# A change to a kernel

A Trainium2 kernel in raw Bass. Each change is traced through the code before it is run; then its result is given, and at the end why.

## The inputs

The reference program's inputs, by name, type and shape:

~~~text
dense_ctx: float32 [512, 16]
ids: int32 [512, 32]
tbl_0: float32 [125000, 64]
tbl_1: float32 [1000, 64]
tbl_2: float32 [12500, 64]
tbl_3: float32 [1000, 64]
tbl_4: float32 [1250, 64]
tbl_5: float32 [12500, 64]
tbl_6: float32 [12500, 64]
tbl_7: float32 [1000, 64]
tbl_8: float32 [12500, 64]
tbl_9: float32 [125000, 64]
tbl_10: float32 [1250, 64]
tbl_11: float32 [1250, 64]
tbl_12: float32 [12500, 64]
tbl_13: float32 [1250, 64]
tbl_14: float32 [1000, 64]
tbl_15: float32 [1000, 64]
tbl_16: float32 [1250, 64]
tbl_17: float32 [125000, 64]
tbl_18: float32 [12500, 64]
tbl_19: float32 [1000, 64]
tbl_20: float32 [1000, 64]
tbl_21: float32 [1250, 64]
tbl_22: float32 [1250, 64]
tbl_23: float32 [12500, 64]
tbl_24: float32 [12500, 64]
tbl_25: float32 [1250, 64]
tbl_26: float32 [1000, 64]
tbl_27: float32 [1000, 64]
tbl_28: float32 [1000, 64]
tbl_29: float32 [1000, 64]
tbl_30: float32 [1250, 64]
tbl_31: float32 [1000, 64]
W_top1: float32 [512, 512]
b_top1: float32 [512]
W_top2: float32 [512, 256]
b_top2: float32 [256]
W_top3: float32 [256, 1]
L0_rec_w: float32 [496, 64, 64]
~~~

## The kernel

This version passes the check below.

~~~python
from contextlib import ExitStack
import numpy as np
import concourse.bass as bass
from concourse import mybir
F32 = mybir.dt.float32
F32R = mybir.dt.float32r
I32 = mybir.dt.int32
U32 = mybir.dt.uint32
ALU = mybir.AluOpType
ACT = mybir.ActivationFunctionType
P = 128
FIELDS = 32
EMB = 64
BATCH = 512
BCH = BATCH // P
DENSE = 16
H1, H2 = 512, 256
N1, N2 = H1 // P, H2 // P
BLOCKS = []
for _x in range(1, FIELDS):
    _ms = list(range((_x + 1) // 2))
    if len(BLOCKS) % 2:
        _last = BLOCKS[-1][1]
        _ms.remove(_last)
        _ms.insert(0, _last)
    BLOCKS += [(_x, _m) for _m in _ms]
NB = len(BLOCKS)
QUADS = NB // 4
ZCH = QUADS // 16
CH = 16
WCH = NB // CH
WCOLS = CH * P
STEPS_PER_W = CH // 4
assert NB == 256 and ZCH * P == FIELDS * (FIELDS - 1) // 2 + DENSE
HALVED = 16
HB = BATCH // 2
PARTS = [(x, b, HB) for b in (0, HB) for x in range(HALVED)] + [(x, 0, BATCH) for x in range(HALVED, FIELDS)]
NP = len(PARTS)
NH = sum(x < HALVED for x, _ in BLOCKS)
STEPS = [(n, b, HB) for b in (0, HB) for n in range(0, NH, 4)] + [(n, 0, BATCH) for n in range(NH, NB, 4)]
assert NH == 64
def part_of(n, b):
    x = BLOCKS[n][0]
    return next(j for j, p in enumerate(PARTS) if p[:2] == (x, b))
FIRST, LAST = {}, {}
for _t, (_n, _b, _) in enumerate(STEPS):
    for _i in range(4):
        FIRST.setdefault(part_of(_n + _i, _b), _t)
        LAST[part_of(_n + _i, _b)] = _t
def splits(j):
    return sum(x > 0 for x, _, _ in PARTS[:j + 1])
def half(n):
    x, m = BLOCKS[n]
    return 2 * m + 1 == x
def z_row(n, r):
    q, c = divmod(n, 4)
    return (q // 16) * P + 32 * c + 2 * (q % 16) + r
ER = 10
XR = 4
RAWR = 3
WSR = 7
AHEAD = 2
L_AHEAD = 3
W_AFTER = [1, 3, 6]
H_START = 2
H_AHEAD = 2
L_DVE = 6
L_POOL_FROM = 33
PREP = {0: -1}
for _j in range(1, NP):
    PREP[_j] = max(-1, FIRST.get(_j, FIRST.get(_j + 1)) - AHEAD, LAST.get(_j - XR, -1), PREP[_j - 1])
    assert PREP[_j] < FIRST.get(_j, NB)
PREPS = {t: [j for j in range(NP) if PREP[j] == t] for t in range(-1, len(STEPS))}
W_FIRST = [min(t for t, s in enumerate(STEPS) if s[0] // CH == k) for k in range(WCH)]
W_LAST = [max(t for t, s in enumerate(STEPS) if s[0] // CH == k) for k in range(WCH)]
L_PIECES = {t: [] for t in range(-1, len(STEPS))}
for _i in range(STEPS_PER_W * (L_DVE - 1)):
    _k = 1 + _i // STEPS_PER_W
    L_PIECES[max(0, min(_i, W_FIRST[_k] - L_AHEAD))].append((_k, _i % STEPS_PER_W))
H_AT = [-1]
for _k in range(1, WCH):
    _t = min(t for t in L_PIECES if (_k, 0) in L_PIECES[t]) if _k < L_DVE else W_FIRST[_k] - 9
    H_AT.append(max(-1, _t - H_AHEAD, H_AT[-1], W_LAST[_k - WSR] + 1 if _k >= WSR else -1))
H_CHUNKS = {t: [k for k in range(WCH) if H_AT[k] == t] for t in range(-1, len(STEPS))}
Z_LAST = [max(t for t, s in enumerate(STEPS) if s[0] // 64 == c) for c in range(ZCH)]
L_POOL = {j: [] for j in range(NP)}
for _k in range(L_DVE, WCH):
    L_POOL[min(NP - 1, L_POOL_FROM + 2 * (_k - L_DVE))].append(_k)
def dlrm_tower(nc, tables, ids, w, dense, w1, b1, w2, b2, w3, ident, out):
    with ExitStack() as ctx:
        def sb(name, shape, dt=F32):
            return ctx.enter_context(nc.sbuf_tensor(name, shape, dt))
        def ps(name, shape):
            return ctx.enter_context(nc.psum_tensor(name, shape, F32))
        def sem(name):
            return ctx.enter_context(nc.semaphore(name))
        idx = sb("idx", [P, BCH, FIELDS], I32)
        identity = sb("identity", [P, P])
        emb = sb("emb", [P, ER, BCH, 2, EMB])
        eT = sb("eT", [P, FIELDS // 2, BATCH])
        xh = sb("xh", [P, XR, BATCH], F32R)
        xl = sb("xl", [P, XR, BATCH], F32R)
        raw = sb("raw", [P, RAWR, WCOLS])
        ws = sb("ws", [P, WSR, WCOLS], F32R)
        prod = sb("prod", [P, 2, 4, BATCH])
        select = sb("select", [P, 64])
        zT = sb("zT", [P, ZCH, BATCH])
        denseT = sb("denseT", [P, ZCH, BATCH])
        w1s = sb("w1s", [P, ZCH, H1])
        w2s = sb("w2s", [P, N1, H2])
        w3s = sb("w3s", [P, N2])
        b1s = sb("b1s", [P, N1])
        b2s = sb("b2s", [P, N2])
        h1 = prod[:, len(STEPS) % 2, :, :]
        h2 = sb("h2", [P, N2, BATCH])
        y = sb("y", [1, BATCH])
        pu = ps("pu", [P, 4, BATCH])
        pt = ps("pt", [P, 2, BATCH])
        pz = ps("pz", [P, 2, BATCH])
        s_idx = sem("idx_in")
        s_ident = sem("identity_in")
        s_emb = [sem(f"emb_in{j}") for j in range(NP)]
        s_raw = [sem(f"raw_in{i}") for i in range(RAWR)]
        s_dense = [sem(f"dense_in{c}") for c in range(ZCH)]
        s_mlp = sem("mlp_in")
        zeroed = sem("select_zeroed")
        selected = sem("select_ready")
        wh_ready = sem("w_high_ready")
        wl_dve = sem("w_low_by_vector")
        wl_pool = sem("w_low_by_gpsimd")
        e_twice = sem("e_twice")
        xt_ready = sem("transposed")
        xh_ready = sem("x_high_ready")
        et_ready = sem("eT_ready")
        xl_ready = sem("x_low_ready")
        u_ready = sem("u_ready")
        mult_done = sem("mult_done")
        sum_done = sem("sum_done")
        z_out = sem("z_in_sbuf")
        h1_ready = sem("h1_ready")
        h1_act = sem("h1_by_scalar")
        h1_dve = sem("h1_by_vector")
        h2_ready = sem("h2_ready")
        h2_act = sem("h2_by_scalar")
        h2_dve = sem("h2_by_vector")
        y_ready = sem("y_ready")
        y_out = sem("y_in_sbuf")
        stored = sem("stored")
        block = ctx.enter_context(nc.Block())
        def wl_wait(eng, k):
            if k < L_DVE:
                eng.wait_ge(wl_dve, k + 1)
            else:
                eng.wait_ge(wl_pool, k + 1 - L_DVE)
        def u_of(t, i):
            cols = STEPS[t][2]
            if cols == HB:
                return pu[:, (2 * t + i) % 4, :].rearrange("p (n b) -> p n b", n=2)
            return pu[:, 2 * i:2 * i + 2, :]
        def layer1(n):
            return pt[:, n, :] if n < 2 else pu[:, n, :]
        @block.sync
        def _(sp):
            sp.dma_start(idx[:], ids).then_inc(s_idx, 16)
            sp.dma_start(identity[:], ident).then_inc(s_ident, 16)
            for k in range(WCH):
                if 1 <= k <= RAWR:
                    sp.wait_ge(s_emb[W_AFTER[k - 1]], 16 * (HB // P))
                if k >= RAWR:
                    sp.wait_ge(wh_ready, k - RAWR + 1)
                    wl_wait(sp, k - RAWR)
                for h in range(2):
                    sp.dma_start(raw[EMB * h:EMB * (h + 1), k % RAWR, :],
                                 w[:, k * WCOLS:(k + 1) * WCOLS]).then_inc(s_raw[k % RAWR], 16)
                if k >= 4 and (k - 4) % 3 == 0 and (k - 4) // 3 < ZCH:
                    c = (k - 4) // 3
                    sp.dma_start(denseT[:, c, :], dense[:, c, :]).then_inc(s_dense[c], 16)
                if k >= WCH - ZCH:
                    c = k - (WCH - ZCH)
                    sp.dma_start(w1s[:, c, :], w1[:, c, :]).then_inc(s_mlp, 16)
            sp.dma_start(w2s[:], w2).then_inc(s_mlp, 16)
            sp.dma_start(w3s[:], w3).then_inc(s_mlp, 16)
            sp.dma_start(b1s[:], b1).then_inc(s_mlp, 16)
            sp.dma_start(b2s[:], b2).then_inc(s_mlp, 16)
            sp.wait_ge(y_out, 1)
            sp.dma_start(out, y[:]).then_inc(stored, 16)
            sp.wait_ge(stored, 16)
        def low_part(eng, k, a, b):
            high = ws[EMB:P, k % WSR, a:b]
            return eng.tensor_tensor(high, raw[EMB:P, k % RAWR, a:b], high.bitcast(F32), ALU.subtract)
        @block.gpsimd
        def _(pool):
            pool.wait_ge(s_idx, 16)
            landed = 0
            for j, (x, b, n) in enumerate(PARTS):
                if j >= ER:
                    pool.wait_ge(xt_ready, j - ER + 1)
                for c in range(b // P, (b + n) // P):
                    nc.gpsimd.indirect_dma_start(
                        out=emb[:, j % ER, c - b // P, 0, :], out_offset=None, in_=tables[x],
                        in_offset=bass.IndirectOffsetOnAxis(ap=idx[:, c, x:x + 1].bitcast(U32), axis=0),
                    ).then_inc(s_emb[j], 16)
                if L_POOL[j]:
                    for i in range(landed, j + 1):
                        pool.wait_ge(s_emb[i], 16 * (PARTS[i][2] // P))
                    landed = j + 1
                for k in L_POOL[j]:
                    pool.wait_ge(wh_ready, k + 1)
                    low_part(nc.gpsimd, k, 0, WCOLS).then_inc(wl_pool, 1)
                if L_POOL[j] and j < NP - 1:
                    pool.wait_ge(wl_pool, L_POOL[j][-1] - L_DVE + 1)
        @block.scalar
        def _(act):
            def split_w(k):
                act.wait_ge(s_raw[k % RAWR], 32 * (k // RAWR + 1))
                if k >= WSR:
                    act.wait_ge(u_ready, 2 * (W_LAST[k - WSR] + 1))
                nc.scalar.copy(ws[:, k % WSR, :], raw[:, k % RAWR, :]).then_inc(wh_ready, 1)
            def twice(j):
                n = PARTS[j][2] // P
                act.wait_ge(s_emb[j], 16 * n)
                nc.scalar.copy(emb[:, j % ER, 0:n, 1, :], emb[:, j % ER, 0:n, 0, :]).then_inc(e_twice, 1)
            def prepare(j):
                x, b, n = PARTS[j]
                act.wait_ge(xt_ready, j + 1)
                if x > 0:
                    if LAST.get(j - XR, -1) >= 0:
                        act.wait_ge(u_ready, 2 * (LAST[j - XR] + 1))
                    nc.scalar.copy(xh[:, j % XR, 0:n], pt[:, j % 2, 0:n]).then_inc(xh_ready, 1)
                h = slice(EMB * (x % 2), EMB * (x % 2) + EMB)
                nc.scalar.copy(eT[h, x // 2, b:b + n], pt[h, j % 2, 0:n]).then_inc(et_ready, 1)
            for t in range(-1, len(STEPS)):
                for k in H_CHUNKS[t]:
                    if t >= 0 or k == 0:
                        split_w(k)
                for j in PREPS[t]:
                    twice(j)
                    prepare(j)
                    if j == H_START:
                        for k in H_CHUNKS[-1][1:]:
                            split_w(k)
            act.wait_ge(s_mlp, (ZCH + 4) * 16)
            for n in range(0, N1, 2):
                act.wait_ge(h1_ready, n + 1)
                nc.scalar.activation(h1[:, n, :], layer1(n), ACT.Relu, bias=b1s[:, n:n + 1]).then_inc(h1_act, 1)
            for n in range(0, N2, 2):
                act.wait_ge(h2_ready, n + 1)
                nc.scalar.activation(h2[:, n, :], pu[:, n, :], ACT.Relu, bias=b2s[:, n:n + 1]).then_inc(h2_act, 1)
            act.wait_ge(y_ready, 1)
            nc.scalar.copy(y[:], pz[0:1, 0, :]).then_inc(y_out, 1)
        @block.vector
        def _(dve):
            nc.vector.memset(select[:], 0.0).then_inc(zeroed, 1)
            dve.wait_ge(zeroed, 1)
            nc.vector.memset(select[0:EMB, 30:31], 1.0).then_inc(selected, 1)
            nc.vector.memset(select[EMB:P, 31:32], 1.0).then_inc(selected, 1)
            def split_w(k, part, parts):
                dve.wait_ge(wh_ready, k + 1)
                n = WCOLS // parts
                i = low_part(nc.vector, k, part * n, (part + 1) * n)
                if part == parts - 1:
                    i.then_inc(wl_dve, 1)
            def prepare(j):
                n = PARTS[j][2]
                dve.wait_ge(xh_ready, splits(j))
                dve.wait_ge(et_ready, j + 1)
                nc.vector.tensor_tensor(xl[:, j % XR, 0:n], pt[:, j % 2, 0:n], xh[:, j % XR, 0:n].bitcast(F32),
                                        ALU.subtract).then_inc(xl_ready, 1)
            def multiply(t, i):
                n, b, cols = STEPS[t]
                n, pair = n + 2 * i, 2 * t + i
                (xa, ma), (xb, mb) = BLOCKS[n], BLOCKS[n + 1]
                dve.wait_ge(u_ready, pair + 1)
                dve.wait_ge(et_ready, part_of(n + 1, b) + 1)
                if t >= 2:
                    dve.wait_ge(sum_done, t - 1)
                if ma == mb:
                    e = eT[:, ma:ma + 1, b:b + cols].broadcast_to([P, 2, cols])
                else:
                    e = eT[:, ma:mb + 1:mb - ma, b:b + cols]
                nc.vector.tensor_tensor(prod[:, t % 2, 2 * i:2 * i + 2, 0:cols], u_of(t, i), e,
                                        ALU.mult).then_inc(mult_done, 1)
            def z_rows(c):
                dve.wait_ge(s_dense[c], 16)
                dve.wait_ge(sum_done, Z_LAST[c] + 1)
                nc.vector.tensor_tensor(zT[:, c, :], pz[:, c % 2, :], denseT[:, c, :],
                                        ALU.add).then_inc(z_out, 1)
            for j in PREPS[-1]:
                if j == 1:
                    split_w(0, 0, 1)
                if PARTS[j][0] > 0:
                    prepare(j)
            for t in range(len(STEPS)):
                multiply(t, 0)
                multiply(t, 1)
                for j in PREPS[t]:
                    if PARTS[j][0] > 0:
                        prepare(j)
                for k, i in L_PIECES[t]:
                    split_w(k, i, STEPS_PER_W)
                for c in range(ZCH - 1):
                    if t == Z_LAST[c] + 2:
                        z_rows(c)
            z_rows(ZCH - 1)
            for n in range(1, N1, 2):
                dve.wait_ge(h1_ready, n + 1)
                nc.vector.tensor_scalar(h1[:, n, :], layer1(n), b1s[:, n:n + 1], 0.0, ALU.add,
                                        ALU.max).then_inc(h1_dve, 1)
            for n in range(1, N2, 2):
                dve.wait_ge(h2_ready, n + 1)
                nc.vector.tensor_scalar(h2[:, n, :], pu[:, n, :], b2s[:, n:n + 1], 0.0, ALU.add,
                                        ALU.max).then_inc(h2_dve, 1)
        @block.tensor
        def _(pe):
            def transpose(j):
                pe.wait_ge(e_twice, j + 1)
                if j >= 2:
                    pe.wait_ge(et_ready, j - 1)
                    if splits(j - 2):
                        pe.wait_ge(xl_ready, splits(j - 2))
                for c in range(PARTS[j][2] // P):
                    i = nc.tensor.transpose(pt[:, j % 2, c * P:(c + 1) * P],
                                            emb[:, j % ER, c, :, :].rearrange("p t i -> p (t i)"), identity[:])
                i.then_inc(xt_ready, 1)
            def products(t):
                n0, b, cols = STEPS[t]
                if t in W_FIRST:
                    pe.wait_ge(wh_ready, n0 // CH + 1)
                    wl_wait(pe, n0 // CH)
                for i in range(2):
                    free = 2 * t + i + 1 - (4 if cols == HB else 2)
                    if free > 0:
                        pe.wait_ge(mult_done, free)
                    for a in range(2):
                        n = n0 + 2 * i + a
                        j = part_of(n, b)
                        if FIRST[j] == t:
                            pe.wait_ge(xh_ready, splits(j))
                            pe.wait_ge(xl_ready, splits(j))
                        k, at = n // CH, n % CH * P
                        weights = ws[:, k % WSR, at:at + P]
                        u = u_of(t, i)[:, a, :]
                        nc.tensor.matmul(u, weights, xh[:, j % XR, 0:cols], start=True, stop=False)
                        mm = nc.tensor.matmul(u, weights, xl[:, j % XR, 0:cols], start=False, stop=True)
                    mm.then_inc(u_ready, 1)
            def sums(t):
                n0, b, cols = STEPS[t]
                c, s = divmod(n0 // 4, 16)
                pe.wait_ge(mult_done, 2 * t + 2)
                if s == 0 and c >= 2:
                    pe.wait_ge(z_out, c - 1)
                for a in range(4):
                    k = EMB if half(n0 + a) else P
                    i = nc.tensor.matmul(pz[32 * a:32 * a + 32, c % 2, b:b + cols],
                                         select[0:k, 30 - 2 * s:62 - 2 * s],
                                         prod[0:k, t % 2, a, 0:cols], start=(s == 0), stop=(s == 15))
                i.then_inc(sum_done, 1)
            pe.wait_ge(s_ident, 16)
            pe.wait_ge(selected, 2)
            for j in PREPS[-1]:
                transpose(j)
            for t in range(len(STEPS)):
                products(t)
                for j in PREPS[t]:
                    transpose(j)
                if t >= 1:
                    sums(t - 1)
            def first_layer(n, chunks):
                for c in chunks:
                    i = nc.tensor.matmul(layer1(n), w1s[:, c, n * P:(n + 1) * P], zT[:, c, :],
                                         start=(c == 0), stop=(c == ZCH - 1))
                if c == ZCH - 1:
                    i.then_inc(h1_ready, 1)
            pe.wait_ge(s_mlp, (ZCH + 4) * 16)
            pe.wait_ge(z_out, ZCH - 1)
            pe.wait_ge(et_ready, NP)
            pe.wait_ge(xl_ready, splits(NP - 1))
            first_layer(0, range(ZCH - 1))
            first_layer(1, range(ZCH - 1))
            sums(len(STEPS) - 1)
            first_layer(2, range(ZCH - 1))
            pe.wait_ge(z_out, ZCH)
            for n in range(3):
                first_layer(n, [ZCH - 1])
            first_layer(3, range(ZCH))
            for c in range(N1):
                pe.wait_ge(h1_dve if c % 2 else h1_act, c // 2 + 1)
                for n in range(N2):
                    i = nc.tensor.matmul(pu[:, n, :], w2s[:, c, n * P:(n + 1) * P], h1[:, c, :],
                                         start=(c == 0), stop=(c == N1 - 1))
                    if c == N1 - 1:
                        i.then_inc(h2_ready, 1)
            for c in range(N2):
                pe.wait_ge(h2_dve if c % 2 else h2_act, c // 2 + 1)
                i = nc.tensor.matmul(pz[0:1, 0, :], w3s[:, c:c + 1], h2[:, c, :],
                                     start=(c == 0), stop=(c == N2 - 1))
            i.then_inc(y_ready, 1)
def kernel(**inputs):
    import concourse.bacc as bacc
    from concourse.bass_utils import run_bass_kernel_spmd
    w = np.asarray(inputs["L0_rec_w"])
    pair = {}
    for i in range(FIELDS - 1):
        for j in range(i + 1, FIELDS):
            pair[i, j] = len(pair)
    order = [pair[2 * m + (0 if half(n) else r), x] for n, (x, m) in enumerate(BLOCKS) for r in range(2)]
    w_blocks = np.ascontiguousarray(w[order].transpose(2, 0, 1).reshape(EMB, NB * P))
    rows = np.zeros(ZCH * P, np.int64)
    dense_rows = []
    for n, (x, m) in enumerate(BLOCKS):
        rows[z_row(n, 0)] = pair[2 * m, x]
        if half(n):
            rows[z_row(n, 1)] = len(pair) + len(dense_rows)
            dense_rows.append(z_row(n, 1))
        else:
            rows[z_row(n, 1)] = pair[2 * m + 1, x]
    w1 = np.asarray(inputs["W_top1"])[rows].reshape(ZCH, P, H1).transpose(1, 0, 2)
    dense = np.zeros((ZCH * P, BATCH), np.float32)
    dense[dense_rows] = np.asarray(inputs["dense_ctx"]).T
    dense = dense.reshape(ZCH, P, BATCH).transpose(1, 0, 2)
    arrays = {
        "ids": np.asarray(inputs["ids"]).reshape(BCH, P, FIELDS).transpose(1, 0, 2),
        "w": w_blocks,
        "dense": dense,
        "w1": w1,
        "b1": np.asarray(inputs["b_top1"]).reshape(N1, P).T,
        "w2": np.asarray(inputs["W_top2"]).reshape(N1, P, H2).transpose(1, 0, 2),
        "b2": np.asarray(inputs["b_top2"]).reshape(N2, P).T,
        "w3": np.asarray(inputs["W_top3"]).reshape(N2, P).T,
        "ident": np.eye(P, dtype=np.float32),
    }
    for f in range(FIELDS):
        arrays[f"tbl_{f}"] = np.asarray(inputs[f"tbl_{f}"])
    arrays = {f"in_{k}": np.ascontiguousarray(v) for k, v in arrays.items()}
    nc = bacc.Bacc("TRN2", target_bir_lowering=False, num_devices=1)
    aps = {k[3:]: nc.dram_tensor(k, v.shape, mybir.dt.from_np(v.dtype), kind="ExternalInput").ap()
           for k, v in arrays.items()}
    out = nc.dram_tensor("out_y", (BATCH, 1), F32, kind="ExternalOutput").ap()
    dlrm_tower(nc, [aps[f"tbl_{f}"] for f in range(FIELDS)], aps["ids"], aps["w"], aps["dense"],
               aps["w1"], aps["b1"], aps["w2"], aps["b2"], aps["w3"], aps["ident"],
               out.rearrange("b o -> o b"))
    r = run_bass_kernel_spmd(nc, [arrays], core_ids=[0])
    return r.results[0]["out_y"]
~~~

## The check

Each version is built for the chip and then run in the instruction-level simulator with its race detector on. The run must end, and the outputs must be finite and agree with the reference within bounds. A version can fail by a data race, a semaphore race, a deadlock, NaN or inf, wrong values, a read of memory that it has not written, or a refusal by the build. The simulator fills memory that was never written with NaN and refuses most reads of bytes that still belong to an earlier tile. The race detector takes semaphore waits and drains, with what follows from them, as order. Queue order serves between TensorE's matmuls and transposes, except in the row-tile case below; on another engine it does not order a compute instruction's write after an earlier compute instruction's read, whatever the distance. It also counts as data races, when nothing orders them, two engines on one PSUM bank and 32-partition quadrant, reads included; two matmuls from different row tiles of one tiling mode into one bank and quadrant; and two Pool instructions in which different Q7 cores both read or both write the same 16 partitions, the cores being counted from each operand's start partition. A wait on an engine's compute instruction covers its earlier compute instructions. Most reads of SBUF or PSUM bytes last written under another tensor's name are refused, padding included.

## Change 1, to the kernel above

~~~diff
--- before.py
+++ after.py
@@ -3,7 +3,6 @@
 import concourse.bass as bass
 from concourse import mybir
 F32 = mybir.dt.float32
-F32R = mybir.dt.float32r
 I32 = mybir.dt.int32
 U32 = mybir.dt.uint32
 ALU = mybir.AluOpType
@@ -16,76 +15,45 @@
 DENSE = 16
 H1, H2 = 512, 256
 N1, N2 = H1 // P, H2 // P
-BLOCKS = []
-for _x in range(1, FIELDS):
-    _ms = list(range((_x + 1) // 2))
-    if len(BLOCKS) % 2:
-        _last = BLOCKS[-1][1]
-        _ms.remove(_last)
-        _ms.insert(0, _last)
-    BLOCKS += [(_x, _m) for _m in _ms]
-NB = len(BLOCKS)
-QUADS = NB // 4
-ZCH = QUADS // 16
-CH = 16
-WCH = NB // CH
-WCOLS = CH * P
-STEPS_PER_W = CH // 4
-assert NB == 256 and ZCH * P == FIELDS * (FIELDS - 1) // 2 + DENSE
-HALVED = 16
-HB = BATCH // 2
-PARTS = [(x, b, HB) for b in (0, HB) for x in range(HALVED)] + [(x, 0, BATCH) for x in range(HALVED, FIELDS)]
-NP = len(PARTS)
-NH = sum(x < HALVED for x, _ in BLOCKS)
-STEPS = [(n, b, HB) for b in (0, HB) for n in range(0, NH, 4)] + [(n, 0, BATCH) for n in range(NH, NB, 4)]
-assert NH == 64
-def part_of(n, b):
-    x = BLOCKS[n][0]
-    return next(j for j, p in enumerate(PARTS) if p[:2] == (x, b))
-FIRST, LAST = {}, {}
-for _t, (_n, _b, _) in enumerate(STEPS):
-    for _i in range(4):
-        FIRST.setdefault(part_of(_n + _i, _b), _t)
-        LAST[part_of(_n + _i, _b)] = _t
-def splits(j):
-    return sum(x > 0 for x, _, _ in PARTS[:j + 1])
-def half(n):
-    x, m = BLOCKS[n]
-    return 2 * m + 1 == x
-def z_row(n, r):
-    q, c = divmod(n, 4)
-    return (q // 16) * P + 32 * c + 2 * (q % 16) + r
-ER = 10
-XR = 4
-RAWR = 3
-WSR = 7
-AHEAD = 2
-L_AHEAD = 3
-W_AFTER = [1, 3, 6]
-H_START = 2
-H_AHEAD = 2
-L_DVE = 6
-L_POOL_FROM = 33
-PREP = {0: -1}
-for _j in range(1, NP):
-    PREP[_j] = max(-1, FIRST.get(_j, FIRST.get(_j + 1)) - AHEAD, LAST.get(_j - XR, -1), PREP[_j - 1])
-    assert PREP[_j] < FIRST.get(_j, NB)
-PREPS = {t: [j for j in range(NP) if PREP[j] == t] for t in range(-1, len(STEPS))}
-W_FIRST = [min(t for t, s in enumerate(STEPS) if s[0] // CH == k) for k in range(WCH)]
-W_LAST = [max(t for t, s in enumerate(STEPS) if s[0] // CH == k) for k in range(WCH)]
-L_PIECES = {t: [] for t in range(-1, len(STEPS))}
-for _i in range(STEPS_PER_W * (L_DVE - 1)):
-    _k = 1 + _i // STEPS_PER_W
-    L_PIECES[max(0, min(_i, W_FIRST[_k] - L_AHEAD))].append((_k, _i % STEPS_PER_W))
-H_AT = [-1]
-for _k in range(1, WCH):
-    _t = min(t for t in L_PIECES if (_k, 0) in L_PIECES[t]) if _k < L_DVE else W_FIRST[_k] - 9
-    H_AT.append(max(-1, _t - H_AHEAD, H_AT[-1], W_LAST[_k - WSR] + 1 if _k >= WSR else -1))
-H_CHUNKS = {t: [k for k in range(WCH) if H_AT[k] == t] for t in range(-1, len(STEPS))}
-Z_LAST = [max(t for t, s in enumerate(STEPS) if s[0] // 64 == c) for c in range(ZCH)]
-L_POOL = {j: [] for j in range(NP)}
-for _k in range(L_DVE, WCH):
-    L_POOL[min(NP - 1, L_POOL_FROM + 2 * (_k - L_DVE))].append(_k)
+KP = FIELDS // 2
+QUADS = []
+for _k in range(KP):
+    QUADS += [(_k, _m, False) for _m in range(0, _k - 1, 2)]
+    if _k % 2:
+        QUADS.append((_k, _k - 1, True))
+NQ = len(QUADS)
+ZCH = NQ // 16
+HALVES = 2
+HB = BATCH // HALVES
+HC = HB // P
+STEPS = [(h, s) for h in range(HALVES) for s in range(NQ)]
+NS = len(STEPS)
+NG = HALVES * KP
+assert NQ == 64 and ZCH * P == FIELDS * (FIELDS - 1) // 2 + DENSE
+def blocks(s):
+    k, m, last = QUADS[s]
+    out = [(0, 0, (2 * m, 2 * k), (2 * m + 1, 2 * k)), (1, 0, (2 * m, 2 * k + 1), (2 * m + 1, 2 * k + 1))]
+    if last:
+        return out + [(0, 1, None, (2 * k, 2 * k + 1)), (1, 1, (2 * m, 2 * m + 1), None)]
+    return out + [(0, 1, (2 * m + 2, 2 * k), (2 * m + 3, 2 * k)),
+                  (1, 1, (2 * m + 2, 2 * k + 1), (2 * m + 3, 2 * k + 1))]
+def z_row(s, bank, slot, r):
+    return (s // 16) * P + 32 * (2 * bank + slot) + 2 * (s % 16) + r
+UR = 3
+PR = 4
+WCH = 16
+WQ = NQ // WCH
+W_EARLY = 3
+def mults(t):
+    return sum(2 if QUADS[s][2] else 1 for _, s in STEPS[:t + 1])
+FIRST = {}
+for _t, (_h, _s) in enumerate(STEPS):
+    for _k in {QUADS[_s][0], QUADS[_s][1]}:
+        FIRST.setdefault(_h * KP + _k, _t)
+TURN = {}
+for _g in range(NG):
+    TURN[_g] = max(-1, FIRST[_g] - (1 if _g <= KP // 2 else 2), TURN.get(_g - 1, -1))
+TURNS = {t: [g for g in range(NG) if TURN[g] == t] for t in range(-1, NS)}
 def dlrm_tower(nc, tables, ids, w, dense, w1, b1, w2, b2, w3, ident, out):
     with ExitStack() as ctx:
         def sb(name, shape, dt=F32):
@@ -96,13 +64,10 @@
             return ctx.enter_context(nc.semaphore(name))
         idx = sb("idx", [P, BCH, FIELDS], I32)
         identity = sb("identity", [P, P])
-        emb = sb("emb", [P, ER, BCH, 2, EMB])
-        eT = sb("eT", [P, FIELDS // 2, BATCH])
-        xh = sb("xh", [P, XR, BATCH], F32R)
-        xl = sb("xl", [P, XR, BATCH], F32R)
-        raw = sb("raw", [P, RAWR, WCOLS])
-        ws = sb("ws", [P, WSR, WCOLS], F32R)
-        prod = sb("prod", [P, 2, 4, BATCH])
+        emb = sb("emb", [P, BCH, FIELDS, EMB])
+        eT = sb("eT", [P, KP, BATCH])
+        ws = sb("ws", [P, 2 * NQ, P])
+        prod = sb("prod", [P, PR, 2, 2, HB])
         select = sb("select", [P, 64])
         zT = sb("zT", [P, ZCH, BATCH])
         denseT = sb("denseT", [P, ZCH, BATCH])
@@ -111,290 +76,229 @@
         w3s = sb("w3s", [P, N2])
         b1s = sb("b1s", [P, N1])
         b2s = sb("b2s", [P, N2])
-        h1 = prod[:, len(STEPS) % 2, :, :]
-        h2 = sb("h2", [P, N2, BATCH])
+        h1 = sb("h1", [P, N1, HB])
+        h2 = sb("h2", [P, N2, HB])
         y = sb("y", [1, BATCH])
-        pu = ps("pu", [P, 4, BATCH])
-        pt = ps("pt", [P, 2, BATCH])
-        pz = ps("pz", [P, 2, BATCH])
+        pu = ps("pu", [P, UR, 2, 2, HB])
+        pt = ps("pt", [P, 2 * HB])
+        pz = ps("pz", [P, 2 * HB])
         s_idx = sem("idx_in")
         s_ident = sem("identity_in")
-        s_emb = [sem(f"emb_in{j}") for j in range(NP)]
-        s_raw = [sem(f"raw_in{i}") for i in range(RAWR)]
-        s_dense = [sem(f"dense_in{c}") for c in range(ZCH)]
+        s_emb = [sem(f"emb_in{g}") for g in range(NG)]
+        s_w = [sem(f"w_in{i}") for i in range(WCH)]
+        s_dense = sem("dense_in")
         s_mlp = sem("mlp_in")
         zeroed = sem("select_zeroed")
         selected = sem("select_ready")
-        wh_ready = sem("w_high_ready")
-        wl_dve = sem("w_low_by_vector")
-        wl_pool = sem("w_low_by_gpsimd")
-        e_twice = sem("e_twice")
         xt_ready = sem("transposed")
-        xh_ready = sem("x_high_ready")
         et_ready = sem("eT_ready")
-        xl_ready = sem("x_low_ready")
         u_ready = sem("u_ready")
         mult_done = sem("mult_done")
         sum_done = sem("sum_done")
         z_out = sem("z_in_sbuf")
         h1_ready = sem("h1_ready")
-        h1_act = sem("h1_by_scalar")
-        h1_dve = sem("h1_by_vector")
+        h1_act = sem("h1_in_sbuf")
         h2_ready = sem("h2_ready")
-        h2_act = sem("h2_by_scalar")
-        h2_dve = sem("h2_by_vector")
+        h2_act = sem("h2_in_sbuf")
         y_ready = sem("y_ready")
         y_out = sem("y_in_sbuf")
         stored = sem("stored")
         block = ctx.enter_context(nc.Block())
-        def wl_wait(eng, k):
-            if k < L_DVE:
-                eng.wait_ge(wl_dve, k + 1)
-            else:
-                eng.wait_ge(wl_pool, k + 1 - L_DVE)
-        def u_of(t, i):
-            cols = STEPS[t][2]
-            if cols == HB:
-                return pu[:, (2 * t + i) % 4, :].rearrange("p (n b) -> p n b", n=2)
-            return pu[:, 2 * i:2 * i + 2, :]
-        def layer1(n):
-            return pt[:, n, :] if n < 2 else pu[:, n, :]
+        def l1_out(h, n):
+            if h == 0 or n == 0:
+                return pt[:, 0:HB]
+            return pu[:, (NS + (n - 1) // 2) % UR, (n - 1) % 2, 0, :]
+        def l2_out(h, n):
+            if h == 0:
+                return pt[:, 0:HB]
+            return pu[:, (NS + 1 + n) % UR, 1 - n, 0, :]
+        def l3_out(h):
+            return pt[0:1, 0:HB] if h == 0 else pu[0:1, (NS + 2) % UR, 1, 0, :]
         @block.sync
         def _(sp):
             sp.dma_start(idx[:], ids).then_inc(s_idx, 16)
             sp.dma_start(identity[:], ident).then_inc(s_ident, 16)
-            for k in range(WCH):
-                if 1 <= k <= RAWR:
-                    sp.wait_ge(s_emb[W_AFTER[k - 1]], 16 * (HB // P))
-                if k >= RAWR:
-                    sp.wait_ge(wh_ready, k - RAWR + 1)
-                    wl_wait(sp, k - RAWR)
-                for h in range(2):
-                    sp.dma_start(raw[EMB * h:EMB * (h + 1), k % RAWR, :],
-                                 w[:, k * WCOLS:(k + 1) * WCOLS]).then_inc(s_raw[k % RAWR], 16)
-                if k >= 4 and (k - 4) % 3 == 0 and (k - 4) // 3 < ZCH:
-                    c = (k - 4) // 3
-                    sp.dma_start(denseT[:, c, :], dense[:, c, :]).then_inc(s_dense[c], 16)
-                if k >= WCH - ZCH:
-                    c = k - (WCH - ZCH)
-                    sp.dma_start(w1s[:, c, :], w1[:, c, :]).then_inc(s_mlp, 16)
+            for i in range(WCH):
+                if i >= W_EARLY:
+                    sp.wait_ge(s_emb[i - W_EARLY], 16 * 2 * HC)
+                sp.dma_start(ws[:, 2 * WQ * i:2 * WQ * (i + 1), :], w[:, 2 * WQ * i:2 * WQ * (i + 1), :]
+                             ).then_inc(s_w[i], 16)
+                if i == 5:
+                    sp.dma_start(denseT[:], dense).then_inc(s_dense, 16)
+            sp.dma_start(w1s[:], w1).then_inc(s_mlp, 16)
             sp.dma_start(w2s[:], w2).then_inc(s_mlp, 16)
             sp.dma_start(w3s[:], w3).then_inc(s_mlp, 16)
             sp.dma_start(b1s[:], b1).then_inc(s_mlp, 16)
             sp.dma_start(b2s[:], b2).then_inc(s_mlp, 16)
-            sp.wait_ge(y_out, 1)
+            sp.wait_ge(y_out, 2)
             sp.dma_start(out, y[:]).then_inc(stored, 16)
             sp.wait_ge(stored, 16)
-        def low_part(eng, k, a, b):
-            high = ws[EMB:P, k % WSR, a:b]
-            return eng.tensor_tensor(high, raw[EMB:P, k % RAWR, a:b], high.bitcast(F32), ALU.subtract)
         @block.gpsimd
         def _(pool):
             pool.wait_ge(s_idx, 16)
-            landed = 0
-            for j, (x, b, n) in enumerate(PARTS):
-                if j >= ER:
-                    pool.wait_ge(xt_ready, j - ER + 1)
-                for c in range(b // P, (b + n) // P):
-                    nc.gpsimd.indirect_dma_start(
-                        out=emb[:, j % ER, c - b // P, 0, :], out_offset=None, in_=tables[x],
-                        in_offset=bass.IndirectOffsetOnAxis(ap=idx[:, c, x:x + 1].bitcast(U32), axis=0),
-                    ).then_inc(s_emb[j], 16)
-                if L_POOL[j]:
-                    for i in range(landed, j + 1):
-                        pool.wait_ge(s_emb[i], 16 * (PARTS[i][2] // P))
-                    landed = j + 1
-                for k in L_POOL[j]:
-                    pool.wait_ge(wh_ready, k + 1)
-                    low_part(nc.gpsimd, k, 0, WCOLS).then_inc(wl_pool, 1)
-                if L_POOL[j] and j < NP - 1:
-                    pool.wait_ge(wl_pool, L_POOL[j][-1] - L_DVE + 1)
+            for g in range(NG):
+                h, k = divmod(g, KP)
+                for x in (2 * k, 2 * k + 1):
+                    for c in range(h * HC, (h + 1) * HC):
+                        nc.gpsimd.indirect_dma_start(
+                            out=emb[:, c, x, :], out_offset=None, in_=tables[x],
+                            in_offset=bass.IndirectOffsetOnAxis(ap=idx[:, c, x:x + 1].bitcast(U32), axis=0),
+                        ).then_inc(s_emb[g], 16)
         @block.scalar
         def _(act):
-            def split_w(k):
-                act.wait_ge(s_raw[k % RAWR], 32 * (k // RAWR + 1))
-                if k >= WSR:
-                    act.wait_ge(u_ready, 2 * (W_LAST[k - WSR] + 1))
-                nc.scalar.copy(ws[:, k % WSR, :], raw[:, k % RAWR, :]).then_inc(wh_ready, 1)
-            def twice(j):
-                n = PARTS[j][2] // P
-                act.wait_ge(s_emb[j], 16 * n)
-                nc.scalar.copy(emb[:, j % ER, 0:n, 1, :], emb[:, j % ER, 0:n, 0, :]).then_inc(e_twice, 1)
-            def prepare(j):
-                x, b, n = PARTS[j]
-                act.wait_ge(xt_ready, j + 1)
-                if x > 0:
-                    if LAST.get(j - XR, -1) >= 0:
-                        act.wait_ge(u_ready, 2 * (LAST[j - XR] + 1))
-                    nc.scalar.copy(xh[:, j % XR, 0:n], pt[:, j % 2, 0:n]).then_inc(xh_ready, 1)
-                h = slice(EMB * (x % 2), EMB * (x % 2) + EMB)
-                nc.scalar.copy(eT[h, x // 2, b:b + n], pt[h, j % 2, 0:n]).then_inc(et_ready, 1)
-            for t in range(-1, len(STEPS)):
-                for k in H_CHUNKS[t]:
-                    if t >= 0 or k == 0:
-                        split_w(k)
-                for j in PREPS[t]:
-                    twice(j)
-                    prepare(j)
-                    if j == H_START:
-                        for k in H_CHUNKS[-1][1:]:
-                            split_w(k)
-            act.wait_ge(s_mlp, (ZCH + 4) * 16)
-            for n in range(0, N1, 2):
-                act.wait_ge(h1_ready, n + 1)
-                nc.scalar.activation(h1[:, n, :], layer1(n), ACT.Relu, bias=b1s[:, n:n + 1]).then_inc(h1_act, 1)
-            for n in range(0, N2, 2):
-                act.wait_ge(h2_ready, n + 1)
-                nc.scalar.activation(h2[:, n, :], pu[:, n, :], ACT.Relu, bias=b2s[:, n:n + 1]).then_inc(h2_act, 1)
-            act.wait_ge(y_ready, 1)
-            nc.scalar.copy(y[:], pz[0:1, 0, :]).then_inc(y_out, 1)
+            for g in range(NG):
+                h, k = divmod(g, KP)
+                act.wait_ge(xt_ready, g + 1)
+                nc.scalar.copy(eT[:, k, h * HB:(h + 1) * HB], pt[:, 0:HB]).then_inc(et_ready, 1)
+            act.wait_ge(s_mlp, 16 * 5)
+            for h in range(HALVES):
+                for n in range(N1):
+                    act.wait_ge(h1_ready, h * N1 + n + 1)
+                    if h and n == 0:
+                        act.wait_ge(h2_ready, N2)
+                    nc.scalar.activation(h1[:, n, :], l1_out(h, n), ACT.Relu, bias=b1s[:, n:n + 1]).then_inc(h1_act, 1)
+                for n in range(N2):
+                    act.wait_ge(h2_ready, h * N2 + n + 1)
+                    if h and n == 0:
+                        act.wait_ge(y_ready, 1)
+                    nc.scalar.activation(h2[:, n, :], l2_out(h, n), ACT.Relu, bias=b2s[:, n:n + 1]).then_inc(h2_act, 1)
+                act.wait_ge(y_ready, h + 1)
+                nc.scalar.copy(y[:, h * HB:(h + 1) * HB], l3_out(h)).then_inc(y_out, 1)
         @block.vector
         def _(dve):
             nc.vector.memset(select[:], 0.0).then_inc(zeroed, 1)
             dve.wait_ge(zeroed, 1)
             nc.vector.memset(select[0:EMB, 30:31], 1.0).then_inc(selected, 1)
             nc.vector.memset(select[EMB:P, 31:32], 1.0).then_inc(selected, 1)
-            def split_w(k, part, parts):
-                dve.wait_ge(wh_ready, k + 1)
-                n = WCOLS // parts
-                i = low_part(nc.vector, k, part * n, (part + 1) * n)
-                if part == parts - 1:
-                    i.then_inc(wl_dve, 1)
-            def prepare(j):
-                n = PARTS[j][2]
-                dve.wait_ge(xh_ready, splits(j))
-                dve.wait_ge(et_ready, j + 1)
-                nc.vector.tensor_tensor(xl[:, j % XR, 0:n], pt[:, j % 2, 0:n], xh[:, j % XR, 0:n].bitcast(F32),
-                                        ALU.subtract).then_inc(xl_ready, 1)
-            def multiply(t, i):
-                n, b, cols = STEPS[t]
-                n, pair = n + 2 * i, 2 * t + i
-                (xa, ma), (xb, mb) = BLOCKS[n], BLOCKS[n + 1]
-                dve.wait_ge(u_ready, pair + 1)
-                dve.wait_ge(et_ready, part_of(n + 1, b) + 1)
-                if t >= 2:
-                    dve.wait_ge(sum_done, t - 1)
-                if ma == mb:
-                    e = eT[:, ma:ma + 1, b:b + cols].broadcast_to([P, 2, cols])
+            def multiply(t):
+                h, s = STEPS[t]
+                k, m, last = QUADS[s]
+                b = slice(h * HB, (h + 1) * HB)
+                dve.wait_ge(u_ready, t + 1)
+                dve.wait_ge(et_ready, h * KP + k + 1)
+                if t >= PR:
+                    dve.wait_ge(sum_done, t - PR + 1)
+                if last:
+                    nc.vector.tensor_tensor(prod[:, t % PR, 0, :, :], pu[:, t % UR, 0, :, :], eT[:, m:m + 2, b],
+                                            ALU.mult).then_inc(mult_done, 1)
+                    nc.vector.tensor_tensor(prod[:, t % PR, 1, :, :], pu[:, t % UR, 1, :, :],
+                                            eT[:, m:m + 1, b].broadcast_to([P, 2, HB]),
+                                            ALU.mult).then_inc(mult_done, 1)
                 else:
-                    e = eT[:, ma:mb + 1:mb - ma, b:b + cols]
-                nc.vector.tensor_tensor(prod[:, t % 2, 2 * i:2 * i + 2, 0:cols], u_of(t, i), e,
-                                        ALU.mult).then_inc(mult_done, 1)
-            def z_rows(c):
-                dve.wait_ge(s_dense[c], 16)
-                dve.wait_ge(sum_done, Z_LAST[c] + 1)
-                nc.vector.tensor_tensor(zT[:, c, :], pz[:, c % 2, :], denseT[:, c, :],
-                                        ALU.add).then_inc(z_out, 1)
-            for j in PREPS[-1]:
-                if j == 1:
-                    split_w(0, 0, 1)
-                if PARTS[j][0] > 0:
-                    prepare(j)
-            for t in range(len(STEPS)):
-                multiply(t, 0)
-                multiply(t, 1)
-                for j in PREPS[t]:
-                    if PARTS[j][0] > 0:
-                        prepare(j)
-                for k, i in L_PIECES[t]:
-                    split_w(k, i, STEPS_PER_W)
-                for c in range(ZCH - 1):
-                    if t == Z_LAST[c] + 2:
-                        z_rows(c)
-            z_rows(ZCH - 1)
-            for n in range(1, N1, 2):
-                dve.wait_ge(h1_ready, n + 1)
-                nc.vector.tensor_scalar(h1[:, n, :], layer1(n), b1s[:, n:n + 1], 0.0, ALU.add,
-                                        ALU.max).then_inc(h1_dve, 1)
-            for n in range(1, N2, 2):
-                dve.wait_ge(h2_ready, n + 1)
-                nc.vector.tensor_scalar(h2[:, n, :], pu[:, n, :], b2s[:, n:n + 1], 0.0, ALU.add,
-                                        ALU.max).then_inc(h2_dve, 1)
+                    e = eT[:, m:m + 2, b].rearrange("p (o s) b -> p o s b", o=1).broadcast_to([P, 2, 2, HB])
+                    nc.vector.tensor_tensor(prod[:, t % PR, :, :, :], pu[:, t % UR, :, :, :], e,
+                                            ALU.mult).then_inc(mult_done, 1)
+            def z_rows(h, c):
+                i = h * ZCH + c
+                b = slice(h * HB, (h + 1) * HB)
+                dve.wait_ge(s_dense, 16)
+                dve.wait_ge(sum_done, h * NQ + 16 * c + 16)
+                nc.vector.tensor_tensor(zT[:, c, b], pz[:, 0:HB], denseT[:, c, b], ALU.add).then_inc(z_out, 1)
+            for t in range(NS):
+                multiply(t)
+                if t >= 17 and t % 16 == 1:
+                    z_rows(*divmod(t // 16 - 1, ZCH))
+            z_rows(HALVES - 1, ZCH - 1)
         @block.tensor
         def _(pe):
-            def transpose(j):
-                pe.wait_ge(e_twice, j + 1)
-                if j >= 2:
-                    pe.wait_ge(et_ready, j - 1)
-                    if splits(j - 2):
-                        pe.wait_ge(xl_ready, splits(j - 2))
-                for c in range(PARTS[j][2] // P):
-                    i = nc.tensor.transpose(pt[:, j % 2, c * P:(c + 1) * P],
-                                            emb[:, j % ER, c, :, :].rearrange("p t i -> p (t i)"), identity[:])
+            def transpose(g):
+                h, k = divmod(g, KP)
+                pe.wait_ge(s_emb[g], 16 * 2 * HC)
+                if g >= 1:
+                    pe.wait_ge(et_ready, g)
+                for c in range(HC):
+                    i = nc.tensor.transpose(pt[:, c * P:(c + 1) * P],
+                                            emb[:, h * HC + c, 2 * k:2 * k + 2, :].rearrange("p f e -> p (f e)"),
+                                            identity[:])
                 i.then_inc(xt_ready, 1)
             def products(t):
-                n0, b, cols = STEPS[t]
-                if t in W_FIRST:
-                    pe.wait_ge(wh_ready, n0 // CH + 1)
-                    wl_wait(pe, n0 // CH)
-                for i in range(2):
-                    free = 2 * t + i + 1 - (4 if cols == HB else 2)
-                    if free > 0:
-                        pe.wait_ge(mult_done, free)
-                    for a in range(2):
-                        n = n0 + 2 * i + a
-                        j = part_of(n, b)
-                        if FIRST[j] == t:
-                            pe.wait_ge(xh_ready, splits(j))
-                            pe.wait_ge(xl_ready, splits(j))
-                        k, at = n // CH, n % CH * P
-                        weights = ws[:, k % WSR, at:at + P]
-                        u = u_of(t, i)[:, a, :]
-                        nc.tensor.matmul(u, weights, xh[:, j % XR, 0:cols], start=True, stop=False)
-                        mm = nc.tensor.matmul(u, weights, xl[:, j % XR, 0:cols], start=False, stop=True)
-                    mm.then_inc(u_ready, 1)
+                h, s = STEPS[t]
+                k, m, last = QUADS[s]
+                b = slice(h * HB, (h + 1) * HB)
+                if h == 0 and s % WQ == 0:
+                    pe.wait_ge(s_w[s // WQ], 16)
+                if FIRST[h * KP + k] == t:
+                    pe.wait_ge(et_ready, h * KP + k + 1)
+                if t >= UR:
+                    pe.wait_ge(mult_done, mults(t - UR))
+                for slot in range(2):
+                    for bank in range(2):
+                        e = (k if bank == 0 else m) if last and slot else k
+                        rows = slice(EMB * bank, EMB * (bank + 1))
+                        i = nc.tensor.matmul(pu[:, t % UR, bank, slot, :], ws[rows, 2 * s + slot, :], eT[rows, e, b],
+                                             start=True, stop=True)
+                i.then_inc(u_ready, 1)
             def sums(t):
-                n0, b, cols = STEPS[t]
-                c, s = divmod(n0 // 4, 16)
-                pe.wait_ge(mult_done, 2 * t + 2)
-                if s == 0 and c >= 2:
-                    pe.wait_ge(z_out, c - 1)
-                for a in range(4):
-                    k = EMB if half(n0 + a) else P
-                    i = nc.tensor.matmul(pz[32 * a:32 * a + 32, c % 2, b:b + cols],
-                                         select[0:k, 30 - 2 * s:62 - 2 * s],
-                                         prod[0:k, t % 2, a, 0:cols], start=(s == 0), stop=(s == 15))
+                h, s = STEPS[t]
+                zi, q = h * ZCH + s // 16, s % 16
+                pe.wait_ge(mult_done, mults(t))
+                if q == 0 and zi >= 1:
+                    pe.wait_ge(z_out, zi)
+                for bank in range(2):
+                    for slot in range(2):
+                        a = 2 * bank + slot
+                        i = nc.tensor.matmul(pz[32 * a:32 * a + 32, 0:HB], select[:, 30 - 2 * q:62 - 2 * q],
+                                             prod[:, t % PR, bank, slot, :], start=(q == 0), stop=(q == 15))
                 i.then_inc(sum_done, 1)
-            pe.wait_ge(s_ident, 16)
-            pe.wait_ge(selected, 2)
-            for j in PREPS[-1]:
-                transpose(j)
-            for t in range(len(STEPS)):
-                products(t)
-                for j in PREPS[t]:
-                    transpose(j)
-                if t >= 1:
-                    sums(t - 1)
-            def first_layer(n, chunks):
+            def layer1(h, n, chunks):
                 for c in chunks:
-                    i = nc.tensor.matmul(layer1(n), w1s[:, c, n * P:(n + 1) * P], zT[:, c, :],
+                    i = nc.tensor.matmul(l1_out(h, n), w1s[:, c, n * P:(n + 1) * P], zT[:, c, h * HB:(h + 1) * HB],
                                          start=(c == 0), stop=(c == ZCH - 1))
                 if c == ZCH - 1:
                     i.then_inc(h1_ready, 1)
-            pe.wait_ge(s_mlp, (ZCH + 4) * 16)
-            pe.wait_ge(z_out, ZCH - 1)
-            pe.wait_ge(et_ready, NP)
-            pe.wait_ge(xl_ready, splits(NP - 1))
-            first_layer(0, range(ZCH - 1))
-            first_layer(1, range(ZCH - 1))
-            sums(len(STEPS) - 1)
-            first_layer(2, range(ZCH - 1))
-            pe.wait_ge(z_out, ZCH)
-            for n in range(3):
-                first_layer(n, [ZCH - 1])
-            first_layer(3, range(ZCH))
-            for c in range(N1):
-                pe.wait_ge(h1_dve if c % 2 else h1_act, c // 2 + 1)
-                for n in range(N2):
-                    i = nc.tensor.matmul(pu[:, n, :], w2s[:, c, n * P:(n + 1) * P], h1[:, c, :],
+            def layer2(h, n):
+                for c in range(N1):
+                    pe.wait_ge(h1_act, h * N1 + c + 1)
+                    i = nc.tensor.matmul(l2_out(h, n), w2s[:, c, n * P:(n + 1) * P], h1[:, c, :],
                                          start=(c == 0), stop=(c == N1 - 1))
-                    if c == N1 - 1:
-                        i.then_inc(h2_ready, 1)
-            for c in range(N2):
-                pe.wait_ge(h2_dve if c % 2 else h2_act, c // 2 + 1)
-                i = nc.tensor.matmul(pz[0:1, 0, :], w3s[:, c:c + 1], h2[:, c, :],
-                                     start=(c == 0), stop=(c == N2 - 1))
-            i.then_inc(y_ready, 1)
+                i.then_inc(h2_ready, 1)
+            def layer3(h):
+                for c in range(N2):
+                    pe.wait_ge(h2_act, h * N2 + c + 1)
+                    i = nc.tensor.matmul(l3_out(h), w3s[:, c:c + 1], h2[:, c, :], start=(c == 0), stop=(c == N2 - 1))
+                i.then_inc(y_ready, 1)
+            pe.wait_ge(s_ident, 16)
+            pe.wait_ge(selected, 2)
+            for g in TURNS[-1]:
+                transpose(g)
+            mlp_at = TURN[NG - 1] + 2
+            for t in range(NS):
+                products(t)
+                for g in TURNS[t]:
+                    transpose(g)
+                if t % 2 and t >= 3:
+                    sums(t - 3)
+                    sums(t - 2)
+                n = t - mlp_at
+                if n == 0:
+                    pe.wait_ge(s_mlp, 16 * 5)
+                    pe.wait_ge(z_out, ZCH)
+                    pe.wait_ge(et_ready, NG)
+                if 0 <= n < N1:
+                    if n >= 1:
+                        pe.wait_ge(h1_act, n)
+                    layer1(0, n, range(ZCH))
+                elif N1 <= n < N1 + N2:
+                    pe.wait_ge(h1_act, N1)
+                    if n > N1:
+                        pe.wait_ge(h2_act, n - N1)
+                    layer2(0, n - N1)
+                elif n == N1 + N2:
+                    pe.wait_ge(h2_act, N2)
+                    layer3(0)
+            sums(NS - 2)
+            pe.wait_ge(z_out, HALVES * ZCH - 1)
+            pe.wait_ge(mult_done, mults(NS - 1))
+            pe.wait_ge(y_out, 1)
+            for n in range(N1):
+                layer1(1, n, range(ZCH - 1))
+            sums(NS - 1)
+            pe.wait_ge(z_out, HALVES * ZCH)
+            for n in range(N1):
+                layer1(1, n, [ZCH - 1])
+            for n in range(N2):
+                layer2(1, n)
+            layer3(1)
 def kernel(**inputs):
     import concourse.bacc as bacc
     from concourse.bass_utils import run_bass_kernel_spmd
@@ -403,17 +307,22 @@
     for i in range(FIELDS - 1):
         for j in range(i + 1, FIELDS):
             pair[i, j] = len(pair)
-    order = [pair[2 * m + (0 if half(n) else r), x] for n, (x, m) in enumerate(BLOCKS) for r in range(2)]
-    w_blocks = np.ascontiguousarray(w[order].transpose(2, 0, 1).reshape(EMB, NB * P))
+    w_blocks = np.zeros((P, 2 * NQ, P), np.float32)
     rows = np.zeros(ZCH * P, np.int64)
     dense_rows = []
-    for n, (x, m) in enumerate(BLOCKS):
-        rows[z_row(n, 0)] = pair[2 * m, x]
-        if half(n):
-            rows[z_row(n, 1)] = len(pair) + len(dense_rows)
-            dense_rows.append(z_row(n, 1))
-        else:
-            rows[z_row(n, 1)] = pair[2 * m + 1, x]
+    for s in range(NQ):
+        k, m, last = QUADS[s]
+        for bank, slot, *halves in blocks(s):
+            for r, fields in enumerate(halves):
+                if fields is None:
+                    rows[z_row(s, bank, slot, r)] = len(pair) + len(dense_rows)
+                    dense_rows.append(z_row(s, bank, slot, r))
+                    continue
+                block = w[pair[fields]]
+                if not (last and slot and bank == 0):
+                    block = block.T
+                w_blocks[EMB * bank:EMB * (bank + 1), 2 * s + slot, EMB * r:EMB * (r + 1)] = block
+                rows[z_row(s, bank, slot, r)] = pair[fields]
     w1 = np.asarray(inputs["W_top1"])[rows].reshape(ZCH, P, H1).transpose(1, 0, 2)
     dense = np.zeros((ZCH * P, BATCH), np.float32)
     dense[dense_rows] = np.asarray(inputs["dense_ctx"]).T
~~~

### Trace

**Step 1. Hunks in order.**
- F32R goes. The tables become `QUADS` (k, m, last), `STEPS` (half, quad), `FIRST`, `TURN`, `mults`.
- Buffers: `emb` holds every field and `ws` is fully resident [128,128,128]. `prod` has 4 slots, `h1` is separate, and `xh`, `xl`, `raw` go.
- PSUM: `pu` [P,3,2,2,256], `pt` and `pz` one 512-column tensor each.
- Semaphores: `s_emb` per g, `s_w` per chunk, one `s_dense`; the split-related ones go.
- Queues: sync loads 16 chunks. gpsimd only gathers. ACT copies transposes and runs all MLP activations. DVE multiplies and adds dense. PE uses K=64 products in two row tiles, and the MLP runs per half.
- Host: `w_blocks` is rebuilt with zero halves, and `rows` and `dense_rows` follow `blocks`.

**Step 2. Space.** `pu` is 3·2·2·256·4 = 12288 B, six banks; with `pt` and `pz` that makes eight, exactly full. SBUF: emb 32768, eT 32768, ws 65536, prod 16384, zT+denseT+w1s 24576, w2s+h1 8192, h2+y 4096, small ones about 1.3 KB. The total is about 185.6 KB, well under 208 KiB.

**Step 3. Tables.** QUADS holds k/2 quads for even k and (k+1)/2 for odd: 28+36 = 64. First quad index per k: 1→0, 2→1, 3→2, 4→4, 8→16, 9→20, 15→56. TURN: g=0,1→-1, g=2→0, g=3→1, g=8→15, g=9→18, g=15→54, g=16,17→62, g=31→118. Each TURN is below its FIRST, so each transpose is issued before its product.

**Step 4. Do row tiles meet in one bank?** `pu[:, t % UR, bank, slot, :]` with `rows = slice(EMB * bank, ...)`: each (slot, bank) pair of 512 columns is exactly 2 KiB. Row tile 0 writes only bank 0 of a slot and row tile 64 only bank 1. Both `ws` and `eT` start at the same partition. The second column slot's `start=True` clears bits after a one-matmul group, which loses nothing. `u_ready` sits on the last matmul; the Trainium skill's TensorE page says matmuls complete in program order, and the check lets a wait cover earlier ones. Rows closed.

**Step 5. Algebra.** Slot 0, bank 0 moves field 2k against transposed blocks of (2m,2k), (2m+1,2k) and is multiplied by eT[m]: correct. For last, (0,1): moving eT[0:64,k] is field 2k, the block is untransposed, the output is in rows 64–127, multiplied by eT[m+1]=eT[k], whose upper half is field 2k+1. For last, (1,1): moving eT[64:128,m] is field 2m+1, transposed, multiplied by eT[m] rows 0–63, field 2m. Empty halves have zero weights from `np.zeros`, so the product is a finite zero. Two per last quad times eight gives 16 dense rows. The selector column 30 lands at 2q, matching `z_row` with a = 2·bank+slot.

**Step 6. Operand shapes.** The four-dimensional multiply has three free dims per operand (e: step 0 ×2, 512 ×2, 1 ×256), and the engine's tensor_tensor layout takes 3-D patterns. Only one input is in PSUM. m+2 ≤ k+1 ≤ 16 stays in bounds.

**Step 7. pu and prod recycling.** `products(t)` waits `mults(t - UR)`: t=3 waits mults(0)=2, as quad 0 is last and increments twice. `multiply(t)` waits `sum_done` t-3, so sums(t-4) has left slot t%4. PE runs sums(t-3), sums(t-2) on odd t. Can that lock? products(6) needs multiply(3), which needs no sum. products(8) needs multiply(5), hence sum_done 2, issued at t=3. sums(4) and sums(5), at t=7, need multiply(5) likewise. Final: products(127) needs multiply(124), sum_done 121; sums up to 123 were issued at t=125. No cycle.

**Step 8. Single pz bank.** sums(15) is issued at t=17; DVE reaches `z_rows(0,0)` after multiply(17) and waits 16. sums(16), at t=19, waits `z_out` 1. products(18) and products(19) need only multiply(15), multiply(16). At t=65 index 3 comes out; t=113 gives index 6; index 7 follows the loop. sums(112) waits z_out 7, at t=115, after multiply(113). Reads and writes of pz never overlap.

**Step 9. Transposes.** `pe.wait_ge(et_ready, g)` follows ACT's copy of g-1, and ACT waits `xt_ready` g+1. Four gathers give 64 on `s_emb[g]`, the full total. products waits `et_ready` at the first step of k; every m is smaller, and ACT's copies are covered in order. Multiply waits for k too. `emb` is never overwritten. Unthrottled gathers: 128 are issued without a wait; the Trainium skill's hang page warns of too many descriptors for the Pool carveout but gives no count that decides this, so it stays a small risk.

**Step 10. First-half MLP.** `mlp_at` is 120. t=120 waits `s_mlp` 80 (five DMAs), z_out 4 and `et_ready` 32, so pt has been read. t=121–123 wait h1_act 1–3 before overwriting pt; t=124 waits 4, t=125 h2_act 1, t=126 h2_act 2. ACT has completed its 32 copies by then. Only pt is used, so products in pu are untouched.

**Step 11. Second-half MLP.** PE waits all multiplies and `y_out` 1. l1 outputs: pt; pu slot 2 bank 0; slot 2 bank 1; slot 0 bank 0. l2: slot 0 bank 1; slot 1 bank 0. l3: slot 1 bank 1. All differ, so open accumulation groups in pt and three pu banks cannot clear each other, and sums(127) goes to pz. K=128 writes follow row-tile writes only after the mult_done wait. z_out 7 covers chunks 0–2, z_out 8 chunk 3. ACT waits `h2_ready` 2 before rewriting h1 and `y_ready` 1 before h2. Counts 5–8, 3–4 and 2 match PE increments; sync waits y_out 2.

**Step 12. Remaining reads.** `s_w[s // WQ]` precedes each chunk's first use; half two reuses resident weights. DVE waits `s_dense`. b1s and b2s are covered by ACT's s_mlp wait. `select` memsets are ordered by `zeroed` and PE waits selected 2. Every semaphore has one producing queue or is awaited at its full sum.

**Step 13. Forecast.** No fault was found. The riskiest new access is two row tiles writing `pu` concurrently, closed by the bank index equal to the row half; next is the single pz, closed by `pe.wait_ge(z_out, zi)`. A pass is expected, with leftover doubt about the unthrottled gathers.

Verdict before the run: it passes the check (chance of passing: 88 in 100).

### Result

The version passed the check. It also gave the right result on a Trainium2 chip.

## Why change 1 passed

A near version failed with a data race:

~~~text
PsumBankConflict: PSUM bank conflict (core 0): PE WRITE(pt) and the earlier Activation READ(pt) both use PSUM bank 6, partitions 0-31, and nothing orders them: the earlier instruction is Activation instruction #1 and engine PE is only synchronized with Activation instructions through #0.
Prior Instruction I-482 : ACT TensorCopy wait:S[transposed]>=1 out=[dt.float32@eT_set:[[8192, 128], [1, 256]]] in=[dt.float32@pt_set:[[512, 128], [1, 256]]]  update:S[eT_ready]++1
[cut]
~~~

From that version to this one:

~~~diff
--- before.py
+++ after.py
@@ -81,6 +81,6 @@
         y = sb("y", [1, BATCH])
         pu = ps("pu", [P, UR, 2, 2, HB])
-        pt = ps("pt", [P, 2, HB])
-        pz = ps("pz", [P, 2, HB])
+        pt = ps("pt", [P, 2 * HB])
+        pz = ps("pz", [P, 2 * HB])
         s_idx = sem("idx_in")
         s_ident = sem("identity_in")
@@ -106,13 +106,13 @@
         block = ctx.enter_context(nc.Block())
         def l1_out(h, n):
-            if h == 0 or n < 2:
-                return pt[:, n % 2, :]
-            return pu[:, NS % UR, n - 2, 0, :]
+            if h == 0 or n == 0:
+                return pt[:, 0:HB]
+            return pu[:, (NS + (n - 1) // 2) % UR, (n - 1) % 2, 0, :]
         def l2_out(h, n):
             if h == 0:
-                return pt[:, n % 2, :]
-            return pu[:, (NS + 1) % UR, n, 0, :]
+                return pt[:, 0:HB]
+            return pu[:, (NS + 1 + n) % UR, 1 - n, 0, :]
         def l3_out(h):
-            return pt[0:1, 0, :] if h == 0 else pz[0:1, 0, :]
+            return pt[0:1, 0:HB] if h == 0 else pu[0:1, (NS + 2) % UR, 1, 0, :]
         @block.sync
         def _(sp):
@@ -150,5 +150,5 @@
                 h, k = divmod(g, KP)
                 act.wait_ge(xt_ready, g + 1)
-                nc.scalar.copy(eT[:, k, h * HB:(h + 1) * HB], pt[:, g % 2, :]).then_inc(et_ready, 1)
+                nc.scalar.copy(eT[:, k, h * HB:(h + 1) * HB], pt[:, 0:HB]).then_inc(et_ready, 1)
             act.wait_ge(s_mlp, 16 * 5)
             for h in range(HALVES):
@@ -194,8 +194,8 @@
                 dve.wait_ge(s_dense, 16)
                 dve.wait_ge(sum_done, h * NQ + 16 * c + 16)
-                nc.vector.tensor_tensor(zT[:, c, b], pz[:, i % 2, :], denseT[:, c, b], ALU.add).then_inc(z_out, 1)
+                nc.vector.tensor_tensor(zT[:, c, b], pz[:, 0:HB], denseT[:, c, b], ALU.add).then_inc(z_out, 1)
             for t in range(NS):
                 multiply(t)
-                if t >= 20 and t % 16 == 4:
+                if t >= 17 and t % 16 == 1:
                     z_rows(*divmod(t // 16 - 1, ZCH))
             z_rows(HALVES - 1, ZCH - 1)
@@ -205,8 +205,8 @@
                 h, k = divmod(g, KP)
                 pe.wait_ge(s_emb[g], 16 * 2 * HC)
-                if g >= 2:
-                    pe.wait_ge(et_ready, g - 1)
+                if g >= 1:
+                    pe.wait_ge(et_ready, g)
                 for c in range(HC):
-                    i = nc.tensor.transpose(pt[:, g % 2, c * P:(c + 1) * P],
+                    i = nc.tensor.transpose(pt[:, c * P:(c + 1) * P],
                                             emb[:, h * HC + c, 2 * k:2 * k + 2, :].rearrange("p f e -> p (f e)"),
                                             identity[:])
@@ -233,10 +233,10 @@
                 zi, q = h * ZCH + s // 16, s % 16
                 pe.wait_ge(mult_done, mults(t))
-                if q == 0 and zi >= 2:
-                    pe.wait_ge(z_out, zi - 1)
+                if q == 0 and zi >= 1:
+                    pe.wait_ge(z_out, zi)
                 for bank in range(2):
                     for slot in range(2):
                         a = 2 * bank + slot
-                        i = nc.tensor.matmul(pz[32 * a:32 * a + 32, zi % 2, :], select[:, 30 - 2 * q:62 - 2 * q],
+                        i = nc.tensor.matmul(pz[32 * a:32 * a + 32, 0:HB], select[:, 30 - 2 * q:62 - 2 * q],
                                              prod[:, t % PR, bank, slot, :], start=(q == 0), stop=(q == 15))
                 i.then_inc(sum_done, 1)
@@ -276,12 +276,14 @@
                     pe.wait_ge(et_ready, NG)
                 if 0 <= n < N1:
-                    if n >= 2:
-                        pe.wait_ge(h1_act, n - 1)
+                    if n >= 1:
+                        pe.wait_ge(h1_act, n)
                     layer1(0, n, range(ZCH))
                 elif N1 <= n < N1 + N2:
-                    pe.wait_ge(h1_act, n - 1)
+                    pe.wait_ge(h1_act, N1)
+                    if n > N1:
+                        pe.wait_ge(h2_act, n - N1)
                     layer2(0, n - N1)
                 elif n == N1 + N2:
-                    pe.wait_ge(h2_act, 1)
+                    pe.wait_ge(h2_act, N2)
                     layer3(0)
             sums(NS - 2)
~~~

The place most easily broken is `pt`. A half batch is 256 fp32 columns, 1 KiB, so two halves fit one 2 KiB bank. The Trainium skill's PSUM page says to guard by bank and quadrant, not by address; the check counts PE against ACT there as a race.

The near version allocated `pt` as `[P, 2, HB]` and treated `g % 2` as a double buffer. Transpose 1 waited for no copy (`if g >= 2`), so nothing kept it from writing half 1 while ACT copied half 0. The message fits: the earlier instruction is the ACT copy with `wait:S[transposed]>=1`, the copy of g=0, an ACT READ of `pt`, bank 6, with PE synchronised only through Activation #0. It names the PE side only as a write of `pt`; only transpose 1 fits, because transpose 0 comes before that copy and `products(0)` then waits for `et_ready` 2.

This version uses only `pt[:, 0:HB]` and has `if g >= 1:` / `pe.wait_ge(et_ready, g)`. Transpose g therefore starts after copy g-1, and ACT waits `xt_ready` g+1 before reading. The same repair is carried through `pz` with `pe.wait_ge(z_out, zi)` and through the first-half layers with `h1_act` and `h2_act` waits; the near version's run shows only the conflict between a transpose and a copy in `pt`. In the earlier kernel each `pt` part was 512 columns, a full bank, so alternating was safe there.

The trace in hindsight. The forecast was right. Step 9 decided it: `pe.wait_ge(et_ready, g)` puts each transpose behind the copy of g-1, and step 10 carries the same order through the first-half layers. Step 8 does it for `pz`, with sums(16) at t=19 after the row addition issued at t=17. Step 13 ranked the two row tiles in `pu` first; `pt`, where the near version fell, it did not name. Recounted: TURN values, slots, banks, semaphore totals and the SBUF sum all agree. The one open doubt, 128 gathers without a throttle, is settled for this shape by the simulator pass and the right result on the chip.

To carry over. When a PSUM buffer is halved in columns, check whether its two alternating parts now share one 2 KiB bank; if they do, each write by one engine and the other engine's read of the previous part must be ordered, here by making the write wait for the read.
